# A change to a kernel

A Trainium2 kernel in raw Bass. Each change is traced through the code before it is run; then its result is given, and at the end why.

## The inputs

From the reference program:

~~~python
kernel_name = 'mk_perceiver_d1_seqx_r2_0ea943'
~~~

The reference program's inputs, by name, type and shape:

~~~text
x: float32 [2, 512, 512]
ctx_2048: float32 [2, 8192, 1024]
mask_BxS2_if0: int32 [2, 8192]
L0_xattn_W_in: float32 [512, 512]
L0_xattn_b_in: float32 [512]
L0_xattn_g_res: float32 [512]
L0_xattn_g_init: float32 [1024]
L0_attn_w_qkv: float32 [512, 1536]
L0_attn_b_qkv: float32 [1536]
L0_attn_w_out: float32 [512, 512]
L0_attn_b_out: float32 [512]
L0_ffn_Wg: float32 [512, 8]
L0_ffn_W1: float32 [8, 512, 1024]
L0_ffn_b1: float32 [8, 1024]
L0_ffn_W2: float32 [8, 1024, 512]
L0_ffn_b2: float32 [8, 512]
~~~

## The kernel

This version passes the check below. Parts that the changes do not touch are left out, as marked.

~~~python
import math
from contextlib import ExitStack
import concourse.bass as bass
from concourse import mybir
F32 = mybir.dt.float32
F32R = mybir.dt.float32r
BF16 = mybir.dt.bfloat16
I32 = mybir.dt.int32
U32 = mybir.dt.uint32
ALU = mybir.AluOpType
ACT = mybir.ActivationFunctionType
AX = mybir.AxisListType
P = 128
B, L, D = 2, 512, 512
T = B * L
NT = T // P
LT = L // P
DC = D // P
# ... lines 19 to 21 left out
HEADS, HD = D // 32, 32
# ... lines 23 to 27 left out
ORDER = [b * (L // P) + i for b in range(B) for i in range(AROWS // P)] + \
        [b * (L // P) + i for b in range(B) for i in range(AROWS // P, L // P)]
E, H = 8, 1024
HC = H // P
# ... lines 32 to 35 left out
SLOT_TILES = 2 * T // P + E - 1
FULL_TILES = 2 * T // P
LATE = SLOT_TILES - FULL_TILES
TC = SLOT_TILES + 1
WQ = 4
WCOLS = DC * H + HC * D
QCOLS = WCOLS // WQ
def perceiver_layer(nc, x_in, ctx_in, lens_in, w_in, b_in, g_res, g_init, w_qkv, b_qkv, w_out, b_out,
                    w_gate, w1, b1, w2, b2, out):
    x_rows = x_in.rearrange("b (i p) d -> p (b i) d", p=P)
    with ExitStack() as ctx:
        def sem(name):
            return ctx.enter_context(nc.semaphore(name))
# ... lines 49 to 51 left out
        banks = [t[:] for t in banks_lo] + [head_banks[:, h, :] for h in range(4)] + [t[:] for t in banks_hi]
        BASE = 16512
        K = 1024
        def place(name, shape, dtype, at):
            return nc.alloc_sbuf_tensor_at(name, shape, dtype, offset=BASE + at)
        x_res = place("x_res", [P, NT, D], F32, 0)
        SMALL, RAW, MID, BIG = 16 * K, 27 * K, 43 * K, 79 * K
# ... lines 59 to 68 left out
        ident = small("ident", [P, P], F32)
        before = small("before", [P, P], F32)
# ... lines 71 to 90 left out
        patches = place("patches", [P, B * LT, D], F32, BIG + 32 * K)
        decay = place("decay", [P, B * LT, L], F32, BIG + 48 * K)
        w_in_sb = place("w_in_sb", [P, DC, D], F32, BIG + 64 * K)
        w_inT_hi = place("w_inT_hi", [P, DC, D], F32R, BIG + 72 * K)
        w_inT_lo = [place(f"w_inT_lo{k}", [P, D], F32R, at) for k, at in
# ... lines 96 to 98 left out
        hn = place("hn", [P, 2, D], F32, BIG + 84 * K)
# ... lines 100 to 108 left out
        plug = place("plug", [P, B, L], F32, BIG + 103 * K)
        ones_f = place("ones_f", [P, L], F32, BIG + 107 * K)
        gap = place("gap", [P, 2, L], F32, BIG + 109 * K)
        blocks = place("blocks", [16, B, 16, 32], BF16, BIG + 113 * K)
        b_in_row = place("b_in_row", [P, D], F32, BIG + 126 * K)
        g_init_row = place("g_init_row", [P, D], F32, BIG + 117 * K)
# ... lines 115 to 118 left out
        wq_raw = [place(f"wq_raw{k}", [P, 3 * D], F32, at) for k, at in
                  enumerate((RAW, RAW + 6 * K, MID + 24 * K, MID + 30 * K))]
        b_v_row = small("b_v_row", [P, D], F32)
        b_out_row = small("b_out_row", [P, D], F32)
# ... lines 123 to 126 left out
        wq_hi = place("wq_hi", [P, DC, 3 * D], F32R, BIG)
        wq_lo = place("wq_lo", [P, DC, 3 * D], F32R, BIG + 88 * K)
        xn = place("xn", [P, 2, D], F32, BIG + 24 * K)
# ... lines 130 to 142 left out
        w_out_sb = place("w_out_sb", [P, DC, D], F32, MID + 16 * K)
        w_out_hi = [place(f"w_out_hi{k}", [P, D], F32R, BIG + at * K) for k, at in enumerate((32, 34, 124, 126))]
        w_out_lo = place("w_out_lo", [P, DC, D], F32R, MID + 16 * K)
        v_sb = place("v_sb", [P, B * AT, D], F32, MID + 24 * K)
        w_gate_sb = small("w_gate_sb", [P, DC, E], F32)
        x3 = place("x3", [P, 2, D], F32, MID + 24 * K)
# ... lines 149 to 205 left out
        tile_used = small("tile_used", [1, TC], I32)
        late_count = small("late_count", [1, LATE], I32)
        slot_token = small("slot_token", [P, TC], I32)
        slot_add = small("slot_add", [P, TC], I32)
        late_scrap = small("late_scrap", [1, LATE, 8], F32)
# ... lines 211 to 215 left out
        x_gath = place("x_gath", [P, 2, D], F32, MID + 32 * K)
        xT_hi = place("xT_hi", [P, DC, P], F32R, MID)
        xT_lo = place("xT_lo", [P, DC, P], F32R, MID + 2 * K)
        h_sb = place("h_sb", [P, H], F32, MID + 4 * K)
        hT_hi = place("hT_hi", [P, HC, P], F32R, MID + 8 * K)
        hT_lo = place("hT_lo", [P, HC, P], F32R, MID + 12 * K)
        b1_row = place("b1_row", [P, 2, H], F32, MID + 16 * K)
        b2_row = place("b2_row", [P, 2, D], F32, MID + 24 * K)
        y_sb = place("y_sb", [P, 2, D], F32, MID + 28 * K)
        y_late = place("y_late", [P, LATE, D], F32, 0)
        w_hi = place("w_hi", [P, 2 * WCOLS], F32R, BIG)
        w_lo = place("w_lo", [P, 2 * WCOLS], F32R, BIG + 64 * K)
        x3_dram = nc.dram_tensor("x3_rows", (T + P, D), F32, kind="Internal").ap()
        sum_dram = nc.dram_tensor("sum_rows", (T + (LATE + 1) * P, D), F32, kind="Internal").ap()
# ... lines 230 to 259 left out
        out_stored = [sem("out_stored0"), sem("out_stored1")]
# ... lines 261 to 263 left out
        route_consts, gap2_ready, gap2_exp, ranks_asked, ranked, casts_ready, cast_done, tables_ready, routed = (
            sem(n) for n in ("route_consts", "gap2_ready", "gap2_exp", "ranks_asked", "ranked", "casts_ready",
                             "cast_done", "tables_ready", "routed"))
        scores_asked, scores_cast, scored = sem("scores_asked"), sem("scores_cast"), sem("scored")
        raw_loaded, hi_split, lo_split = sem("raw_loaded"), sem("hi_split"), sem("lo_split")
        raw_loaded = [raw_loaded, sem("raw_loaded1")]
        b1_loaded = [sem("b1_loaded0"), sem("b1_loaded1")]
        b2_loaded = [sem("b2_loaded0"), sem("b2_loaded1")]
        picked, gathered = sem("picked"), [sem("gathered0"), sem("gathered1")]
        xg_turned, xT_hi_ready, xT_lo_ready, up_done, h_ready, h_turned2, hT_hi_ready, hT_lo_ready, down_done = (
            sem(n) for n in ("xg_turned", "xT_hi_ready", "xT_lo_ready", "up_done", "h_ready", "h_turned2",
                             "hT_hi_ready", "hT_lo_ready", "down_done"))
        y_added, y_scaled = sem("y_added"), sem("y_scaled")
        y_stored = [sem("y_stored0"), sem("y_stored1")]
        x2_stored = sem("x2_stored")
# ... lines 279 to 285 stand in the diff
            def __init__(self, eng, done):
                self.eng, self.done, self.count = eng, done, 0
            def step(self, ins):
                ins.then_inc(self.done, 1)
                self.count += 1
            def join(self):
                self.eng.wait_ge(self.done, self.count)
            def then(self, ins):
                self.step(ins)
                self.join()
        def unit_bank(b, u):
            return (0, 1, 6)[((2 * DC + AT) * b + u) % 3]
        def group_of(n):
            return n // (NWIN * DC), n // NWIN % DC, n % NWIN
# ... lines 300 to 309 stand in the diff
            for k in range(LATE):
                count = eng.value_load(late_count[0:1, bass.ds(k, 1)], min_val=16, max_val=32)
                eng.nop(nofuse=True)
                eng.wait_ge(late_stored[k], count)
                eng.nop(nofuse=True)
        @block.sync
        def _(sp):
            def w_quarter(e, q):
                if q < 2:
                    return w1[bass.ds(e, 1), q * 2 * P:(q + 1) * 2 * P, :].rearrange("a (k p) n -> p (a k) n", p=P)
                return w2[bass.ds(e, 1), (q - 2) * 4 * P:(q - 1) * 4 * P, :].rearrange("a (k p) n -> p (a k) n", p=P)
            def load_quarter(e, q):
                n = H if q < 2 else D
                sp.dma_start(w_raw[:, q % 2, :].rearrange("p (k n) -> p k n", n=n),
                             w_quarter(e, q)).then_inc(raw_loaded[q % 2], 16)
# ... lines 325 to 329 left out
            for b in range(B):
                sp.dma_start(ctx_sb[:, b * LT:(b + 1) * LT, :],
                             ctx_in[b, 0:L, :].rearrange("(k p) d -> p k d", p=P)).then_inc(ctx_loaded[b], 16)
# ... lines 333 to 338 left out
            for i in range(NT):
                sp.wait_ge(x2_ready, i + 1)
                sp.dma_start(sum_dram[i * P:(i + 1) * P, :], x_res[:, i, :]).then_inc(x2_stored, 16)
                sp.wait_ge(x3_ready, i + 1)
                sp.dma_start(x3_dram[i * P:(i + 1) * P, :], x3[:, i % 2, :]).then_inc(x3_stored[i % 2], 16)
                if i == 0:
                    for k in range(LATE + 1):
                        sp.dma_start(sum_dram[T + k * P:T + (k + 1) * P, :], x_res[:, 0, :]).then_inc(x2_stored, 16)
                    sp.dma_start(x3_dram[T:T + P, :], x_res[:, 0, :]).then_inc(x2_stored, 16)
                if i in (1, 2, 6, 7):
                    n = (1, 2, 6, 7).index(i)
                    sp.wait_ge(hi_split, n + 1)
                    sp.wait_ge(lo_split, n + 1)
                    load_quarter((n + 2) // WQ, (n + 2) % WQ)
            def load_b1(t, r, first=False):
# ... lines 354 to 365 stand in the diff
                load = sp.value_load(tile_loads[0:1, bass.ds(t, 1)], min_val=0, max_val=1)
                e = sp.value_load(tile_next[0:1, bass.ds(t, 1)], min_val=0, max_val=E - 1)
                e_after = sp.value_load(tile_after[0:1, bass.ds(t, 1)], min_val=0, max_val=E - 1)
                sp.wait_ge(hi_split, WQ * t + WQ)
                sp.wait_ge(lo_split, WQ * t + WQ)
                sp.nop(nofuse=True)
                with sp.If(load == 1):
                    for q in range(WQ):
                        sp.wait_ge(hi_split, WQ * t + WQ + q + 1)
                        sp.wait_ge(lo_split, WQ * t + WQ + q + 1)
                        load_quarter(e if q < 2 else e_after, q % 2 + 2 if q < 2 else q - 2)
                with sp.Else():
                    for q in range(2):
                        sp.sem_inc(raw_loaded[q], 32)
                sp.nop(nofuse=True)
            sp.wait_ge(tables_ready, 1)
            for r in range(2):
                sp.wait_ge(x3_stored[r], 16 * NT // 2)
            load_b1(0, 0, True)
            load_b2(0, 0, True)
            def tile(t, r, first=False):
                load_b1(t + 1, 1 - r, first)
# ... lines 388 to 402 stand in the diff
            sp.wait_ge(out_stored[1], 16)
        @block.gpsimd
        def _(pool):
            pool.memset(ident[:], 0.0).then_inc(consts, 1)
            pool.memset(before[:], 1.0).then_inc(consts, 1)
            pool.memset(ones_bf[:], 1.0).then_inc(consts, 1)
            pool.memset(lnb[:], LOGP).then_inc(consts, 1)
            pool.memset(ones_f[:], 1.0).then_inc(consts, 1)
            pool.memset(diag16[:], 0.0).then_inc(consts, 1)
            pool.wait_ge(consts, 6)
            pool.affine_select(out=ident[:], in_=ident[:], compare_op=ALU.not_equal, fill=1.0, base=0,
                               pattern=[[-1, P]], channel_multiplier=1).then_inc(consts2, 1)
            pool.affine_select(out=before[:], in_=before[:], compare_op=ALU.is_gt, fill=0.0, base=0,
                               pattern=[[1, P]], channel_multiplier=-1).then_inc(consts2, 1)
            pool.affine_select(out=diag16[:], in_=diag16[:], compare_op=ALU.not_equal, fill=1.0, base=0,
# ... lines 418 to 448 left out
            pool.iota(late_place[:], [[1, TC]], base=-(FULL_TILES - 1), channel_multiplier=0, **exact).then_inc(route_consts, 1)
            for k in range(LATE):
# ... lines 451 to 453 left out
            def gather(t, r, first=False):
                if not first:
                    pool.wait_ge(xg_turned, t - 1)
                pool.tensor_copy(gather_at[r][:], slot_token[:, bass.ds(t, 1)]).then_inc(picked, 1)
                pool.wait_ge(picked, t + 1)
                pool.nop(nofuse=True)
                pool.indirect_dma_start(out=x_gath[:, r, :], out_offset=None, in_=x3_dram,
                                        in_offset=bass.IndirectOffsetOnAxis(ap=gather_at[r][:].bitcast(U32), axis=0)
                                        ).then_inc(gathered[r], 16)
            def pick_score(t, r, first=False):
                if not first:
                    pool.wait_ge(y_scaled, t - 1)
                pool.tensor_copy(score_col[:, r:r + 1], slot_score[:, bass.ds(t, 1)]).then_inc(score_picked, 1)
            def add_rows(t, r, first=False):
                pool.wait_ge(y_scaled, t + 1)
                pool.tensor_copy(add_at[r][:], slot_add[:, bass.ds(t, 1)]).then_inc(placed, 1)
                pool.wait_ge(placed, t + 1)
                if not first:
                    pool.wait_ge(y_stored[1 - r], 16 * (t // 2 + r))
                pool.nop(nofuse=True)
                pool.indirect_dma_start(out=sum_dram, out_offset=bass.IndirectOffsetOnAxis(ap=add_at[r][:].bitcast(U32), axis=0),
                                        in_=y_sb[:, r, :], in_offset=None, compute_op=ALU.add).then_inc(y_stored[r], 16)
            pool.wait_ge(routed, 1)
            pool.wait_ge(x2_stored, 16 * (NT + LATE + 2))
            for r in range(2):
                pool.wait_ge(x3_stored[r], 16 * NT // 2)
            gather(0, 0, True)
            gather(1, 1, True)
            pool.wait_ge(scored, 1)
            pick_score(0, 0, True)
            pick_score(1, 1, True)
# ... lines 485 to 490 stand in the diff
                for r in range(2):
                    gather(2 * j + r, r)
                    pick_score(2 * j + r - 1, 1 - r)
                    add_rows(2 * j + r - 3, 1 - r)
            def late_gather(t):
                pool.wait_ge(xg_turned, t - 1)
                pool.indirect_dma_start(out=x_gath[:, t % 2, :], out_offset=None, in_=x3_dram,
                                        in_offset=bass.IndirectOffsetOnAxis(ap=slot_token[:, t:t + 1].bitcast(U32), axis=0)
# ... lines 499 to 504 stand in the diff
                if k > 0:
                    pool.wait_ge(late_stored[k - 1], before_it)
                    pool.nop(nofuse=True)
                else:
                    for r in range(2):
                        pool.wait_ge(y_stored[r], 16 * (FULL_TILES // 2))
                pool.indirect_dma_start(out=sum_dram, out_offset=bass.IndirectOffsetOnAxis(ap=slot_add[:, t:t + 1].bitcast(U32), axis=0),
                                        in_=y_late[:, k, :], in_offset=None, compute_op=ALU.add).then_inc(late_stored[k], 16)
            pool.wait_ge(late_ready, 1)
            for t in range(FULL_TILES, FULL_TILES + 3):
                late_gather(t)
                if t == FULL_TILES:
                    pick_score(t - 1, 1)
                add_rows(t - 3, (t - 3) % 2)
            for t in range(FULL_TILES + 3, SLOT_TILES):
                late_gather(t)
                late_add(t - 3 - FULL_TILES)
            for k in range(LATE - 3, LATE):
                late_add(k)
        @block.scalar
        def _(act):
            act.dma_start(b_in_row[:], b_in.partition_broadcast(P)).then_inc(rows_loaded, 16)
            act.dma_start(g_init_row[:], g_init[0:D].partition_broadcast(P)).then_inc(rows_loaded, 16)
            act.dma_start(g_res_col[:], g_res.rearrange("(k p) -> p k", p=P), allow_slow_non_contiguous=True).then_inc(rows_loaded, 16)
            act.dma_start(b_qk_col[:], b_qkv[0:2 * D].rearrange("(k p) -> p k", p=P),
                          allow_slow_non_contiguous=True).then_inc(cols_loaded, 16)
            act.dma_start(w_gate_sb[:], w_gate.rearrange("(k p) e -> p k e", p=P)).then_inc(gate_loaded, 16)
            act.dma_start(b_v_row[:], b_qkv[2 * D:3 * D].partition_broadcast(P)).then_inc(cols_loaded, 16)
# ... lines 533 to 570 left out
            def scale_ctx(first, end):
                act.wait_ge(ctx_scale, 1)
                for i in ORDER[first:end]:
                    act.activation(patches[:, i, :], ctx_sb[:, i, 0:D], ACT.Copy,
# ... lines 575 to 650 left out
            def split_hi(base, q, n):
                act.wait_ge(raw_loaded[q % 2], 16 * (2 * n + q // 2) + 16)
                act.activation(w_hi[:, bass.ds(base + q * QCOLS, QCOLS)], w_raw[:, q % 2, :], ACT.Copy).then_inc(hi_split, 1)
# ... lines 654 to 666 left out
            def take_x(t, r):
                act.wait_ge(xg_turned, t + 1)
                act.activation(xT_hi[:].rearrange("p k t -> p (k t)"), banks[5], ACT.Copy).then_inc(xT_hi_ready, 1)
            def take_h(t):
                act.wait_ge(h_turned2, t + 1)
                for a in range(2):
                    last = act.activation(hT_hi[:, 4 * a:4 * a + 4, :].rearrange("p k t -> p (k t)"), banks[2 + a],
                                          ACT.Relu)
                last.then_inc(hT_hi_ready, 1)
            def give_late(t):
                k = t - FULL_TILES
                act.wait_ge(y_added, t + 1)
                act.wait_ge(scored, 1)
                act.activation(y_late[:, k, :], y_late[:, k, :], ACT.Copy, scale=slot_score[:, t:t + 1]).then_inc(y_scaled, 1)
            def give_y(t, r):
                if isinstance(t, int) and t >= FULL_TILES:
                    return give_late(t)
# ... lines 684 to 693 stand in the diff
                    split_next(1)
                    if not last:
                        take_x(t + 1, 1 - r)
                    if not first:
                        give_y(t - 1, 1 - r)
# ... lines 699 to 711 stand in the diff
                    split_hi(base, q, t + 1)
                act.wait_ge(hi_split, WQ * t + WQ)
                act.nop(nofuse=True)
                with act.If(load == 1):
                    base = act.snap((e % 2) * WCOLS)
# ... lines 717 to 729 stand in the diff
            with act.Fori(0, FULL_TILES // 2 - 1) as j:
# ... lines 731 to 741 stand in the diff
            dve.wait_ge(consts, 6)
            dve.wait_ge(lens_loaded, 16)
            own.then(dve.tensor_copy(lens_f[:], lens_i[:].rearrange("p b j -> p (b j)")))
            for b in range(B):
                dve.tensor_tensor_scan(within[:, b, :], ones_f[:, 0:NJ], lens_f[:, b * NJ:(b + 1) * NJ], 0.0,
                                       ALU.mult, ALU.add).then_inc(lens_scanned, 1)
            for i in range(NT):
                if i % LT == 0:
                    dve.wait_ge(x_loaded[i // LT], 16)
                own.step(dve.bn_stats(bn[:, i, :], x_res[:, i, :]))
            own.join()
            for i in range(NT):
                own.step(dve.bn_aggr(mv[:, i, :], bn[:, i, :]))
            own.join()
            dve.tensor_scalar(var_eps[:], mv[:, :, 1], LN_EPS, None, ALU.add).then_inc(var_ready, 1)
# ... lines 757 to 762 left out
            own.then(dve.tensor_scalar(wrap[:], bidx[:], 0.0, float(L), ALU.is_lt, ALU.mult))
# ... lines 764 to 906 left out
            def split_lo(base, q, n):
                dve.wait_ge(raw_loaded[q % 2], 16 * (2 * n + q // 2) + 16)
                dve.wait_ge(hi_split, WQ * n + q + 1)
                dve.tensor_tensor(w_lo[:, bass.ds(base + q * QCOLS, QCOLS)], w_raw[:, q % 2, :],
                                  w_hi[:, bass.ds(base + q * QCOLS, QCOLS)].bitcast(F32), ALU.subtract).then_inc(lo_split, 1)
# ... lines 912 to 954 left out
            down = down8[:].unsqueeze(1).to_broadcast([P, NT, E])
            for c in range(2):
                own.then(dve.tensor_reduce(top[c][:], logit[:], AX.X, ALU.max))
                own.then(dve.tensor_tensor(eq[:], logit[:], over_e(top[c][:]), ALU.is_equal))
                own.then(dve.tensor_tensor(eq[:], eq[:], down, ALU.mult))
                own.then(dve.tensor_reduce(rank_key[:], eq[:], AX.X, ALU.max))
                own.then(dve.tensor_tensor(pick[:, c], down, over_e(rank_key[:]), ALU.is_equal))
# ... lines 962 to 969 left out
            dve.sem_inc(ranks_asked, 1)
# ... lines 971 to 983 left out
            own.step(dve.tensor_scalar(pad_row[:, 0:1], token_row[:], float(T), None, ALU.add))
            own.step(dve.tensor_scalar(pad_row[:, 1:2], token_row[:], -1.0, float(-T), ALU.mult, ALU.add))
# ... lines 986 to 1002 left out
            dve.sem_inc(casts_ready, 1)
# ... lines 1004 to 1011 left out
            own.then(dve.tensor_scalar(tile_used[:], tile_e[0:1, :], float(E), None, ALU.is_lt))
# ... lines 1013 to 1020 left out
            dve.sem_inc(tables_ready, 1)
            own.step(dve.tensor_scalar(late_count[:], tile_used[:, FULL_TILES:SLOT_TILES], 16, 16, ALU.mult, ALU.add))
            own.step(dve.tensor_scalar(late_place[:], late_place[:], 0.0, float(P), ALU.max, ALU.mult))
            own.join()
            dve.sem_inc(late_ready, 1)
            own.then(dve.scalar_tensor_tensor(pad_shift[:], slot_token[:], float(T), late_place[:], ALU.is_ge, ALU.mult))
            dve.tensor_tensor(slot_add[:], pad_shift[:], slot_token[:], ALU.add).then_inc(adds_placed, 1)
            left = score[:].rearrange("p c i -> p (c i)")
            for n in range(3):
                own.then(dve.tensor_copy(score_part[n][:], left))
                if n < 2:
                    own.then(dve.tensor_tensor(score_left[n][:], left, score_part[n][:], ALU.subtract))
                    left = score_left[n][:]
# ... lines 1034 to 1037 left out
            dve.sem_inc(scores_asked, 1)
# ... lines 1039 to 1042 left out
            def take_x(t):
                dve.wait_ge(xT_hi_ready, t + 1)
                dve.tensor_tensor(xT_lo[:].rearrange("p k t -> p (k t)"), banks[5],
                                  xT_hi[:].rearrange("p k t -> p (k t)").bitcast(F32), ALU.subtract).then_inc(xT_lo_ready, 1)
            def take_h(t, r):
                dve.wait_ge(up_done, t + 1)
                dve.wait_ge(b1_loaded[r], 16 * (t // 2) + 16)
                for a in range(2):
                    last = dve.tensor_tensor(h_sb[:, a * 512:(a + 1) * 512], banks[a],
                                             b1_row[:, r, a * 512:(a + 1) * 512], ALU.add)
                last.then_inc(h_ready, 1)
            def take_hT(t):
                dve.wait_ge(hT_hi_ready, t + 1)
                for a in range(2):
                    last = dve.scalar_tensor_tensor(hT_lo[:, 4 * a:4 * a + 4, :].rearrange("p k t -> p (k t)"),
                                                    banks[2 + a], 0.0,
                                                    hT_hi[:, 4 * a:4 * a + 4, :].rearrange("p k t -> p (k t)").bitcast(F32),
                                                    ALU.max, ALU.subtract)
                last.then_inc(hT_lo_ready, 1)
            def take_y(t, r, first=False):
# ... lines 1063 to 1077 stand in the diff
                    split_next(1)
                    take_h(t, r)
                    if not last:
                        take_x(t + 1)
                    if not begin:
                        take_y(t - 1, 1 - r, first)
# ... lines 1084 to 1099 stand in the diff
                    split_lo(base, q, t + 1)
                dve.wait_ge(lo_split, WQ * t + WQ)
                dve.nop(nofuse=True)
                with dve.If(load == 1):
                    base = dve.snap((e % 2) * WCOLS)
# ... lines 1105 to 1117 stand in the diff
            tile(1, 1, first=True)
            tile(2, 0, first=True)
            with dve.Fori(1, FULL_TILES // 2 - 1) as j:
# ... lines 1121 to 1129 stand in the diff
            pe.wait_ge(lens_scanned, 2)
            pe.matmul(banks[0][:, 0:B], before[:], within[:, :, NJ - 1], start=True, stop=True).then_inc(prefix_done, 1)
            pe.wait_ge(w_in_loaded, 16)
            for k in range(DC):
                for j in range(DC):
                    last = pe.transpose(banks[(1, 2, 5, 6)[k]][:, j * P:(j + 1) * P], w_in_sb[:, j, k * P:(k + 1) * P], ident[:])
                last.then_inc(w_in_turned, 1)
            def turn_h(n):
                pe.wait_ge(normed, n + 1)
                if n >= 2:
                    pe.wait_ge(hnT_lo_ready, n - 1)
                for k in range(DC):
                    last = pe.transpose(banks[3 + n % 2][:, k * P:(k + 1) * P], hn[:, n % 2, k * P:(k + 1) * P], ident[:])
                last.then_inc(h_turned, 1)
            def embed(n):
# ... lines 1145 to 1162 left out
            def turn_xn(m):
# ... lines 1164 to 1168 left out
                for k in range(DC):
                    last = pe.transpose(banks[3 + m % 2][:, k * P:(k + 1) * P], xn[:, m % 2, k * P:(k + 1) * P], ident[:])
# ... lines 1171 to 1224 left out
            def project_v(b, i):
                m = b * AT + i
                free_unit_bank(b, 2 * DC + i)
                for k in range(DC):
                    for n, (w, xt) in enumerate(part_pairs):
                        last = pe.matmul(banks[unit_bank(b, 2 * DC + i)], xt[:, k, m * P:(m + 1) * P],
                                         w[:, k, 2 * D:3 * D], start=(k == 0 and n == 0), stop=(k == DC - 1 and n == 2))
# ... lines 1232 to 1244 left out
            def turn_max(b):
# ... lines 1246 to 1248 left out
                for q in range(2):
                    last = pe.transpose(banks[7][:, q * P:(q + 1) * P],
                                        max_row[:, b, q].rearrange("p h s x -> p (h s x)"), ident[:])
# ... lines 1252 to 1303 left out
            def turn_x3(i):
# ... lines 1305 to 1307 left out
                for k in range(DC):
                    last = pe.transpose(banks[3 + i % 2][:, k * P:(k + 1) * P], x3[:, i % 2, k * P:(k + 1) * P], ident[:])
# ... lines 1310 to 1335 left out
                    turn_x3(i - 2)
                gate(i - 3)
            pe.wait_ge(ranks_asked, 1)
            pe.matmul(banks[7][:, 0:(NT + 1) * E], ones_bf[:], earlier.rearrange("p i e -> p (i e)"), start=True,
                      stop=False)
            pe.matmul(banks[7][:, 0:NT * E], before_bf[:], chosen.rearrange("p i e -> p (i e)"), start=False,
                      stop=True).then_inc(ranked, 1)
            pe.wait_ge(casts_ready, 1)
            for n in range(2 * NT):
                last = pe.matmul(banks[6][:, 0:3 * TC], lo_hot[:, n, :], cast_token[:, n].rearrange("p a t -> p (a t)"),
                                 start=(n == 0), stop=(n == 2 * NT - 1))
            last.then_inc(cast_done, 1)
            def cast_scores():
                pe.wait_ge(scores_asked, 1)
                for n in range(2 * NT):
# ... lines 1351 to 1447 stand in the diff
            up(0, True)
            turn_x(1, 1)
            turn_hidden(0, True)
            tile(1, 1, first=True)
            tile(2, 0)
            with pe.Fori(1, FULL_TILES // 2 - 1) as j:
# ... lines 1454 to 1462 stand in the diff
        'L0_ffn_W2', 'L0_ffn_b2']
def kernel(**inputs):
    import numpy as _np
    import concourse.bacc as _bacc
    from concourse import mybir as _mybir
    from concourse.bass_utils import run_bass_kernel_spmd as _run
    nc = _bacc.Bacc("TRN2", target_bir_lowering=False, num_devices=1)
    arrays, args = {}, []
    for name in _INS:
        a = _np.ascontiguousarray(inputs[name])
        arrays[f"in_{name}_dram"] = a
        args.append(nc.dram_tensor(f"in_{name}_dram", a.shape, _mybir.dt.from_np(a.dtype), kind="ExternalInput").ap())
    args.append(nc.dram_tensor("out_0_dram", (B, L, D), _mybir.dt.float32, kind="ExternalOutput").ap())
    perceiver_layer(nc, *args)
    r = _run(nc, [arrays], core_ids=[0])
    return r.results[0]["out_0_dram"]
~~~

## The check

Each version is built for the chip and then run in the instruction-level simulator with its race detector on. The run must end, and the outputs must be finite and agree with the reference within bounds. A version can fail by a data race, a semaphore race, a deadlock, NaN or inf, wrong values, a read of memory that it has not written, or a refusal by the build. The simulator fills memory that was never written with NaN and refuses most reads of bytes that still belong to an earlier tile. The race detector takes semaphore waits and drains, with what follows from them, as order. Queue order serves between TensorE's matmuls and transposes, except in the row-tile case below; on another engine it does not order a compute instruction's write after an earlier compute instruction's read, whatever the distance. It also counts as data races, when nothing orders them, two engines on one PSUM bank and 32-partition quadrant, reads included; two matmuls from different row tiles of one tiling mode into one bank and quadrant; and two Pool instructions in which different Q7 cores both read or both write the same 16 partitions, the cores being counted from each operand's start partition. A wait on an engine's compute instruction covers its earlier compute instructions. Most reads of SBUF or PSUM bytes last written under another tensor's name are refused, padding included.

## Change 1, to the kernel above

~~~diff
--- before.py
+++ after.py
@@ -279,7 +279,7 @@
         gate_loaded, score_picked = sem("gate_loaded"), sem("score_picked")
         down_half = sem("down_half")
         placed = sem("placed")
-        adds_placed, late_ready = sem("adds_placed"), sem("late_ready")
+        adds_placed, late_ready, late_cleared = sem("adds_placed"), sem("late_ready"), sem("late_cleared")
         late_stored = [sem(f"late_stored{k}") for k in range(LATE)]
         block = ctx.enter_context(nc.Block())
         class Steps:
@@ -300,10 +300,10 @@
         def out_slot(n):
             b, g, w = group_of(n)
             return 4 * (NWIN * b + w) + g
-        def pass_on(eng, count, n):
+        def pass_on(eng, count, n, by):
             eng.wait_ge(count, n)
             eng.nop(nofuse=True)
-            eng.sem_inc(count, 1)
+            eng.sem_inc(count, by)
         def wait_for_filled(eng):
             for r in range(2):
                 eng.wait_ge(y_stored[r], 16 * (FULL_TILES // 2))
@@ -354,12 +354,18 @@
                 e = sp.value_load(tile_expert[0:1, bass.ds(t, 1)], min_val=0, max_val=E - 1)
                 if not first:
                     sp.wait_ge(h_ready, t - 1)
+                if isinstance(t, int) and t > FULL_TILES:
+                    sp.nop(nofuse=True)
+                    sp.wait_ge(b1_loaded[r], 16 * (t // 2))
                 sp.dma_start(b1_row[:, r, :], b1[bass.ds(e, 1), :].rearrange("a n -> (a n)").partition_broadcast(P)
                              ).then_inc(b1_loaded[r], 16)
             def load_b2(t, r, first=False):
                 e = sp.value_load(tile_expert[0:1, bass.ds(t, 1)], min_val=0, max_val=E - 1)
                 if not first:
                     sp.wait_ge(y_added, t - 1)
+                if isinstance(t, int) and t > FULL_TILES:
+                    sp.nop(nofuse=True)
+                    sp.wait_ge(b2_loaded[r], 16 * (t // 2))
                 sp.dma_start(b2_row[:, r, :], b2[bass.ds(e, 1), :].rearrange("a n -> (a n)").partition_broadcast(P)
                              ).then_inc(b2_loaded[r], 16)
             def load_next_expert(t):
@@ -388,15 +394,14 @@
                 load_next_expert(t)
                 load_b2(t + 1, 1 - r, first)
             tile(0, 0, first=True)
-            with sp.Fori(0, (SLOT_TILES - 3) // 2) as j:
+            with sp.Fori(0, FULL_TILES // 2 - 1) as j:
                 for r in (1, 0):
                     tile(2 * j + 2 - r, r)
-            tile(SLOT_TILES - 2, 1)
+            for t in range(FULL_TILES - 1, SLOT_TILES - 1):
+                tile(t, t % 2)
             load_next_expert(SLOT_TILES - 1)
             for q in range(2):
                 sp.wait_ge(raw_loaded[q], 32 * SLOT_TILES + 48)
-            wait_for_filled(sp)
-            sp.dma_start(out[0], sum_dram[0:L, :]).then_inc(out_stored[0], 16)
             for k in range(LATE):
                 sp.wait_ge(late_stored[k], 32)
             sp.wait_ge(out_stored[0], 16)
@@ -485,6 +490,8 @@
             gather(2, 0)
             gather(3, 1)
             pick_score(2, 0)
+            for k in range(LATE):
+                pool.memset(y_late[:, k, :], 0.0).then_inc(late_cleared, 1)
             pool.wait_ge(adds_placed, 1)
             add_rows(0, 0, True)
             with pool.Fori(2, FULL_TILES // 2) as j:
@@ -499,6 +506,7 @@
                                         ).then_inc(gathered[t % 2], 16)
             def late_add(k):
                 t = FULL_TILES + k
+                pool.wait_ge(late_cleared, LATE)
                 if k > 0:
                     before_it = pool.value_load(late_count[0:1, bass.ds(k, 1)], min_val=16, max_val=32)
                 pool.wait_ge(y_scaled, t + 1)
@@ -684,10 +692,8 @@
                 act.wait_ge(y_added, t + 1)
                 act.wait_ge(score_picked, t + 1)
                 act.activation(y_sb[:, r, :], y_sb[:, r, :], ACT.Copy, scale=score_col[:, r:r + 1]).then_inc(y_scaled, 1)
-            def tile(t, r, first=False, last=False, spare=False):
+            def tile(t, r, first=False, last=False):
                 load = act.value_load(tile_loads[0:1, bass.ds(t, 1)], min_val=0, max_val=1)
-                if spare:
-                    used = act.value_load(tile_used[0:1, bass.ds(t, 1)], min_val=0, max_val=1)
                 e = act.value_load(tile_next[0:1, bass.ds(t, 1)], min_val=0, max_val=E - 1)
                 def work(split_next):
                     split_next(0)
@@ -699,13 +705,6 @@
                     take_h(t)
                     split_next(2)
                     split_next(3)
-                def pass_tile():
-                    if not last:
-                        act.wait_ge(xg_turned, t + 2)
-                        pass_on(act, xT_hi_ready, t + 1)
-                    give_y(t - 1, 1 - r)
-                    act.wait_ge(h_turned2, t + 1)
-                    pass_on(act, hT_hi_ready, t)
                 def split(q):
                     if not first:
                         act.wait_ge((up_done, up_done, down_half, down_done)[q], t)
@@ -717,13 +716,25 @@
                     work(split)
                 with act.Else():
                     act.sem_inc(hi_split, WQ)
-                    if spare:
-                        with act.If(used == 1):
-                            work(lambda q: None)
-                        with act.Else():
-                            pass_tile()
+                    work(lambda q: None)
+                act.nop(nofuse=True)
+            def late_tiles(t):
+                used = act.value_load(tile_used[0:1, bass.ds(t, 1)], min_val=0, max_val=1)
+                act.nop(nofuse=True)
+                with act.If(used == 1):
+                    tile(t, t % 2, last=(t == SLOT_TILES - 1))
+                    if t + 1 < SLOT_TILES:
+                        late_tiles(t + 1)
                     else:
-                        work(lambda q: None)
+                        give_y(t, t % 2)
+                with act.Else():
+                    left = SLOT_TILES - t
+                    give_y(t - 1, 1 - t % 2)
+                    pass_on(act, hi_split, WQ * t + WQ, WQ * left)
+                    if left > 1:
+                        pass_on(act, xT_hi_ready, t + 1, left - 1)
+                    pass_on(act, hT_hi_ready, t, left)
+                    pass_on(act, y_scaled, t, left)
                 act.nop(nofuse=True)
             take_x(0, 0)
             tile(0, 0, first=True)
@@ -731,11 +742,10 @@
                 for r in (1, 0):
                     tile(2 * j + 2 - r, r)
             tile(FULL_TILES - 1, 1)
-            for t in range(FULL_TILES, SLOT_TILES):
-                tile(t, t % 2, last=(t == SLOT_TILES - 1), spare=True)
-            give_y(SLOT_TILES - 1, 0)
+            late_tiles(FULL_TILES)
             wait_for_filled(act)
-            act.dma_start(out[1], sum_dram[L:T, :]).then_inc(out_stored[1], 16)
+            for b in range(B):
+                act.dma_start(out[b], sum_dram[b * L:(b + 1) * L, :]).then_inc(out_stored[b], 16)
         @block.vector
         def _(dve):
             own = Steps(dve, vector_step)
@@ -1063,15 +1073,14 @@
                 dve.wait_ge(down_done, t + 1)
                 dve.wait_ge(b2_loaded[r], 16 * (t // 2) + 16)
                 if isinstance(t, int) and t >= FULL_TILES:
+                    dve.wait_ge(late_cleared, LATE)
                     dve.tensor_tensor(y_late[:, t - FULL_TILES, :], banks[4], b2_row[:, r, :], ALU.add).then_inc(y_added, 1)
                     return
                 if not first:
                     dve.wait_ge(y_stored[r], 16 * (t // 2))
                 dve.tensor_tensor(y_sb[:, r, :], banks[4], b2_row[:, r, :], ALU.add).then_inc(y_added, 1)
-            def tile(t, r, first=False, last=False, begin=False, spare=False):
+            def tile(t, r, first=False, last=False, begin=False):
                 load = dve.value_load(tile_loads[0:1, bass.ds(t, 1)], min_val=0, max_val=1)
-                if spare:
-                    used = dve.value_load(tile_used[0:1, bass.ds(t, 1)], min_val=0, max_val=1)
                 e = dve.value_load(tile_next[0:1, bass.ds(t, 1)], min_val=0, max_val=E - 1)
                 def work(split_next):
                     split_next(0)
@@ -1084,16 +1093,6 @@
                     take_hT(t)
                     split_next(2)
                     split_next(3)
-                def pass_tile():
-                    dve.wait_ge(up_done, t + 1)
-                    dve.wait_ge(b1_loaded[r], 16 * (t // 2) + 16)
-                    pass_on(dve, h_ready, t)
-                    if not last:
-                        dve.wait_ge(xT_hi_ready, t + 2)
-                        pass_on(dve, xT_lo_ready, t + 1)
-                    take_y(t - 1, 1 - r, first)
-                    dve.wait_ge(hT_hi_ready, t + 1)
-                    pass_on(dve, hT_lo_ready, t)
                 def split(q):
                     if not begin:
                         dve.wait_ge((up_done, up_done, down_half, down_done)[q], t)
@@ -1105,13 +1104,26 @@
                     work(split)
                 with dve.Else():
                     dve.sem_inc(lo_split, WQ)
-                    if spare:
-                        with dve.If(used == 1):
-                            work(lambda q: None)
-                        with dve.Else():
-                            pass_tile()
+                    work(lambda q: None)
+                dve.nop(nofuse=True)
+            def late_tiles(t):
+                used = dve.value_load(tile_used[0:1, bass.ds(t, 1)], min_val=0, max_val=1)
+                dve.nop(nofuse=True)
+                with dve.If(used == 1):
+                    tile(t, t % 2, last=(t == SLOT_TILES - 1))
+                    if t + 1 < SLOT_TILES:
+                        late_tiles(t + 1)
                     else:
-                        work(lambda q: None)
+                        take_y(t, t % 2)
+                with dve.Else():
+                    left = SLOT_TILES - t
+                    take_y(t - 1, 1 - t % 2)
+                    pass_on(dve, lo_split, WQ * t + WQ, WQ * left)
+                    if left > 1:
+                        pass_on(dve, xT_lo_ready, t + 1, left - 1)
+                    pass_on(dve, h_ready, t, left)
+                    pass_on(dve, hT_lo_ready, t, left)
+                    pass_on(dve, y_added, t, left)
                 dve.nop(nofuse=True)
             take_x(0)
             tile(0, 0, begin=True)
@@ -1121,9 +1133,7 @@
                 for r in (1, 0):
                     tile(2 * j + 2 - r, r)
             tile(FULL_TILES - 1, 1)
-            for t in range(FULL_TILES, SLOT_TILES):
-                tile(t, t % 2, last=(t == SLOT_TILES - 1), spare=True)
-            take_y(SLOT_TILES - 1, 0)
+            late_tiles(FULL_TILES)
         @block.tensor
         def _(pe):
             pe.wait_ge(consts2, 6)
@@ -1351,97 +1361,83 @@
                     last = pe.matmul(banks[7][:, 0:3 * TC], lo_hot[:, n, :], cast_score[:, n].rearrange("p a t -> p (a t)"),
                                      start=(n == 0), stop=(n == 2 * NT - 1))
                 last.then_inc(scores_cast, 1)
-            def when_used(used, done, n, products, skipped):
-                pe.wait_ge(done, n)
-                pe.nop(nofuse=True)
-                with pe.If(used == 1):
-                    products()
-                with pe.Else():
-                    for count in skipped:
-                        pe.sem_inc(count, 1)
-                pe.nop(nofuse=True)
-            def turn_x(t, r, first=False, used=None):
+            def turn_x(t, r, first=False):
                 pe.wait_ge(gathered[r], 16 * (t // 2) + 16)
                 if not first:
                     pe.wait_ge(xT_lo_ready, t)
-                def turns():
-                    for k in range(DC):
-                        last = pe.transpose(banks[5][:, k * P:(k + 1) * P], x_gath[:, r, k * P:(k + 1) * P], ident[:])
-                    last.then_inc(xg_turned, 1)
-                if used is None:
-                    turns()
-                else:
-                    when_used(used, xg_turned, t, turns, (xg_turned,))
-            def is_used(t):
-                return pe.value_load(tile_used[0:1, bass.ds(t, 1)], min_val=0, max_val=1)
-            def up(t, first=False, used=None):
+                for k in range(DC):
+                    last = pe.transpose(banks[5][:, k * P:(k + 1) * P], x_gath[:, r, k * P:(k + 1) * P], ident[:])
+                last.then_inc(xg_turned, 1)
+            def up(t, first=False):
                 s = 0 if first else half_of(t)
                 pe.wait_ge(xT_lo_ready, t + 1)
                 if not first:
                     pe.wait_ge(h_ready, t)
-                def products():
-                    for k in range(DC):
-                        if k % 2 == 0:
-                            pe.wait_ge(hi_split, WQ * t + 1 + k // 2)
-                            pe.wait_ge(lo_split, WQ * t + 1 + k // 2)
-                        for x_part, w_parts in ((xT_hi, (w_hi, w_lo)), (xT_lo, (w_hi,))):
-                            for a in range(2):
-                                for w in w_parts:
-                                    last = pe.matmul(banks[a], x_part[:, k, :],
-                                                     w[:, bass.ds(s + k * H + a * 512, 512)],
-                                                     start=(k == 0 and x_part is xT_hi and w is w_hi),
-                                                     stop=(k == DC - 1 and x_part is xT_lo))
-                    last.then_inc(up_done, 1)
-                if used is None:
-                    products()
-                else:
-                    when_used(used, up_done, t, products, (up_done,))
-            def down(t, first=False, spare=False):
-                used = is_used(t) if spare else None
+                for k in range(DC):
+                    if k % 2 == 0:
+                        pe.wait_ge(hi_split, WQ * t + 1 + k // 2)
+                        pe.wait_ge(lo_split, WQ * t + 1 + k // 2)
+                    for x_part, w_parts in ((xT_hi, (w_hi, w_lo)), (xT_lo, (w_hi,))):
+                        for a in range(2):
+                            for w in w_parts:
+                                last = pe.matmul(banks[a], x_part[:, k, :],
+                                                 w[:, bass.ds(s + k * H + a * 512, 512)],
+                                                 start=(k == 0 and x_part is xT_hi and w is w_hi),
+                                                 stop=(k == DC - 1 and x_part is xT_lo))
+                last.then_inc(up_done, 1)
+            def down(t, first=False):
                 s = half_of(t)
                 pe.wait_ge(hT_lo_ready, t + 1)
                 if not first:
                     pe.wait_ge(y_added, t)
-                def products():
-                    for k in range(HC):
-                        if k % 4 == 0:
-                            pe.wait_ge(hi_split, WQ * t + 3 + k // 4)
-                            pe.wait_ge(lo_split, WQ * t + 3 + k // 4)
-                        for h_part, w_parts in ((hT_hi, (w_hi, w_lo)), (hT_lo, (w_hi,))):
-                            for w in w_parts:
-                                last = pe.matmul(banks[4], h_part[:, k, :], w[:, bass.ds(s + DC * H + k * D, D)],
-                                                 start=(k == 0 and h_part is hT_hi and w is w_hi),
-                                                 stop=(k == HC - 1 and h_part is hT_lo))
-                        if k == HC // 2 - 1:
-                            last.then_inc(down_half, 1)
-                    last.then_inc(down_done, 1)
-                if spare:
-                    when_used(used, down_done, t, products, (down_half, down_done))
-                else:
-                    products()
-            def turn_hidden(t, first=False, used=None):
+                for k in range(HC):
+                    if k % 4 == 0:
+                        pe.wait_ge(hi_split, WQ * t + 3 + k // 4)
+                        pe.wait_ge(lo_split, WQ * t + 3 + k // 4)
+                    for h_part, w_parts in ((hT_hi, (w_hi, w_lo)), (hT_lo, (w_hi,))):
+                        for w in w_parts:
+                            last = pe.matmul(banks[4], h_part[:, k, :], w[:, bass.ds(s + DC * H + k * D, D)],
+                                             start=(k == 0 and h_part is hT_hi and w is w_hi),
+                                             stop=(k == HC - 1 and h_part is hT_lo))
+                    if k == HC // 2 - 1:
+                        last.then_inc(down_half, 1)
+                last.then_inc(down_done, 1)
+            def turn_hidden(t, first=False):
                 pe.wait_ge(h_ready, t + 1)
                 if not first:
                     pe.wait_ge(hT_lo_ready, t)
-                def turns():
-                    for k in range(HC):
-                        last = pe.transpose(banks[2 + k // 4][:, k % 4 * P:(k % 4 + 1) * P], h_sb[:, k * P:(k + 1) * P],
-                                            ident[:])
-                    last.then_inc(h_turned2, 1)
-                if used is None:
-                    turns()
-                else:
-                    when_used(used, h_turned2, t, turns, (h_turned2,))
+                for k in range(HC):
+                    last = pe.transpose(banks[2 + k // 4][:, k % 4 * P:(k % 4 + 1) * P], h_sb[:, k * P:(k + 1) * P],
+                                        ident[:])
+                last.then_inc(h_turned2, 1)
             def half_of(t):
                 e = pe.value_load(tile_expert[0:1, bass.ds(t, 1)], min_val=0, max_val=E - 1)
                 return pe.snap((e % 2) * WCOLS)
-            def tile(t, r, first=False, last=False, spare=False, spare_before=False):
-                used = is_used(t) if spare else None
-                up(t, used=used)
+            def tile(t, r, first=False, last=False):
+                up(t)
                 if not last:
-                    turn_x(t + 1, 1 - r, used=used)
-                down(t - 1, first, spare_before)
-                turn_hidden(t, used=used)
+                    turn_x(t + 1, 1 - r)
+                down(t - 1, first)
+                turn_hidden(t)
+            def late_tiles(t):
+                used = pe.value_load(tile_used[0:1, bass.ds(t, 1)], min_val=0, max_val=1)
+                pe.nop(nofuse=True)
+                with pe.If(used == 1):
+                    tile(t, t % 2, last=(t == SLOT_TILES - 1))
+                    if t + 1 < SLOT_TILES:
+                        late_tiles(t + 1)
+                    else:
+                        down(t)
+                with pe.Else():
+                    left = SLOT_TILES - t
+                    down(t - 1)
+                    pass_on(pe, up_done, t, left)
+                    if left > 1:
+                        pass_on(pe, xg_turned, t + 1, left - 1)
+                    pass_on(pe, h_turned2, t, left)
+                    pass_on(pe, down_half, t, left)
+                    pass_on(pe, down_done, t, left)
+                pe.nop(nofuse=True)
             pe.wait_ge(tables_ready, 1)
             cast_scores()
             turn_x(0, 0, True)
@@ -1454,9 +1450,7 @@
                 for r in (1, 0):
                     tile(2 * j + 2 - r, r)
             tile(FULL_TILES - 1, 1)
-            for t in range(FULL_TILES, SLOT_TILES):
-                tile(t, t % 2, last=(t == SLOT_TILES - 1), spare=True, spare_before=(t > FULL_TILES))
-            down(SLOT_TILES - 1, spare=True)
+            late_tiles(FULL_TILES)
     return nc
 _INS = ['x', 'ctx_2048', 'mask_BxS2_if0', 'L0_xattn_W_in', 'L0_xattn_b_in', 'L0_xattn_g_res', 'L0_xattn_g_init',
         'L0_attn_w_qkv', 'L0_attn_b_qkv', 'L0_attn_w_out', 'L0_attn_b_out', 'L0_ffn_Wg', 'L0_ffn_W1', 'L0_ffn_b1',
~~~

### Trace

**Step 1. Hunks in order.** Constants: FULL_TILES 16, LATE 7, SLOT_TILES 23.
- Semaphores: `late_cleared` is new. `pass_on` takes `by`.
- SP: waits on `b1_loaded`/`b2_loaded` before loads with t > 16; the loop is split at 15; the store of `out[0]` leaves SP.
- Pool: seven memsets of `y_late`; `late_add` waits for them.
- ACT, DVE: `pass_tile` and `spare` go; a nested `late_tiles` comes; ACT stores both outputs; late `take_y` waits on `late_cleared`.
- PE: `when_used` goes, and a nested `late_tiles` bumps five counts at once.

**Step 2. SP trip counts.** `Fori(0, 7)` runs tiles 1..14, then Python runs 15..21, then `load_next_expert(22)`. That makes 23 calls from 0 to 22, as before. The final count 32*23+48 = 784 fits: 32 per call plus the 48 loaded beforehand. `t % 2` equals r for all of them.

**Step 3. ACT counts when the first unused tile is s.** After tile s-1, `hi_split` = 4(s+1), `xT_hi_ready` = s+1 and `hT_hi_ready` = s. The Else branch runs `give_y(s-1)`, so `y_scaled` = s. The thresholds in `pass_on` are 4s+4, s+1, s and s. With left = 23-s the ends are 96, 23, 23 and 23. For s=16: 68+28 = 96 and 17+6 = 23. For s=22, left is 1 and the xT bump is skipped at 23. If all are used, tile 22 brings `hi_split` to 96 and `give_y(22)` closes the row.

**Step 4. DVE and PE counts.** DVE ends at 96 for `lo_split` and at 23 for xT_lo, h, hT_lo and y_added. PE enters Else with `up_done` s, `xg_turned` s+1 and `h_turned2` s; `down(s-1)` makes both down counts s. Each `pass_on` waits for its own engine's last real increment, so a bump cannot pass an unfinished instruction.

**Step 5. Can the Else branches block each other?** PE `down(s-1)` needs `hT_lo_ready` s, given by DVE tile s-1, and `y_added` s-1. DVE `take_y(s-1)` then needs `down_done` s, b2, and `late_cleared` when s-1 ≥ 16, or `y_stored[1]` 112 when s-1 is 15. ACT needs `y_added` s. For s=16 it also needs `score_picked` 16, which Pool gives at t=16 after `xg_turned` 15 and `y_scaled` 14. No cycle forms. All three engines read the same `tile_used`.

**Step 6. Who fills `y_late` now?** Unused tiles no longer get a product, so their `late_add` reads the memset zeros. `pool.wait_ge(late_cleared, LATE)` covers Pool's own DMA. DVE's write waits on the same count, and ACT follows through `y_added`. All 14 KiB are written under the name `y_late`.

**Step 7. Do the memsets overrun `x_res`, also at offset 0?** Pool has waited for `x2_stored` 16*17: eight row stores, eight pad stores and one x3 pad, all 17. Both `x3_stored` waits at 64 imply that every x3 was made and stored. The lines computing x3 are left out; a read of x_res for it would precede `x3_ready`. The memsets use all partitions from 0, so each Q7 core keeps its own share.

**Step 8. Bias loads after a jump.** Suppose s=17 and `h_ready` jumps to 23. Load 20 needs `h_ready` 19, already met, though load 18 was never consumed. `sp.wait_ge(b1_loaded[0], 160)` demands the ten loads 0,2,..,18. Load 17 asks for 128: eight odd loads, 1..15. The same holds for b2. The removed DVE waits are replaced here. Load 16 lacks the new wait, but `h_ready` 15 comes from real tile 14.

**Step 9. Gathers after a jump.** The removed PE path waited on `gathered[r]` even for an unused tile. `late_gather(t)` waits only for `xg_turned` t-1. PE consumes gathers through s; s+1 onward have no reader. Is gather s+3 ordered behind gather s+1, both in `x_gath[(s+1)%2]`? With s=16, gather 19 needs count 18, supplied by the bump to 23. No wait names `gathered[1]` for gather 17.

**Step 10. Does another wait cover it?** `add_rows(14)` is issued after gather 17 and `add_rows(15)` waits for its store. The Trainium skill's DMA page makes the semaphore write land only after earlier writes of each SDMA engine, which would cover 17→19, and likewise 18→20 through `y_stored`. Gather 19→21 has only `late_add(1)`, waiting `late_stored[0]` ≥ 16 when tile 17 is unused. The final wait for 32 after a single 16 from `late_add` implies another 16 from left-out lines, so a wait at 16 need not mean that the add landed. A write race is therefore real for small s. For s=19 the pair is 20→22; `late_add(2)` then waits `late_stored[1]` ≥ 32, a cover only if queue completion counts.

**Step 11. When does the pair exist?** It needs s+3 ≤ 22, so s ≤ 19. For s ≥ 20, gather 21 follows turned 19 and gather 22 follows turned 20, both real. The 2048 rows over eight experts round up by about half a tile each, giving roughly 20 used tiles. The gate data and routing lines are not printed, so s is not fixed.

**Step 12. Weight loads after the jump.** SP passes the `hi_split` waits freely. If `tile_loads` is 0 on unused tiles, it only does `sem_inc(raw_loaded[q], 32)`. The table's definition is left out, so this cannot be settled.

**Step 13. Output.** ACT stores both halves after `wait_for_filled`: `y_stored` 128 each and `late_stored[k]` at 32 for used tiles. Unused adds put zeros into pad rows. SP waits for both `out_stored`. Gathers and biases left unawaited at the end have no reader.

**Step 14. Weighing.** Counts, branches and zero filling close. The one open fault is the unawaited gather pair, met only if at most 19 tiles are used. Expected routing puts the count near 20, so a pass is more likely than a race. The riskiest new access is the memset over x_res bytes, closed by `pool.wait_ge(x2_stored, 16 * (NT + LATE + 2))` with the `x3_stored` waits.

Verdict before the run: it passes the check (chance of passing: 62 in 100).

### Result

The version failed with a semaphore race.

~~~text
SemaphoreRace: The program ends on core 0 but no engine of the core is ordered after these semaphore increments. Wait for each on core 0 before the program ends (a plain Pool drain also waits for Pool's own DMAs):
  semaphore $202 b1_loaded0: SP (I-1260) (incremented it to 192)
  semaphore $203 b1_loaded1: SP (I-1161) (incremented it to 176)
  semaphore $204 b2_loaded0: SP (I-1342) (incremented it to 192)
  semaphore $205 b2_loaded1: SP (I-1243) (incremented it to 176)
~~~

## Trying a fix

The message names the last bias loads on SP: 22 brings `b1_loaded0` and `b2_loaded0` to 16*12 = 192, and 21 brings `b1_loaded1` and `b2_loaded1` to 16*11 = 176. Loads 22 and 21 themselves wait only for 176 and 160. Before the change, `pass_tile` and `take_y` waited for both biases even of unused tiles. `late_tiles` now jumps past them, so nobody waits for these four increments. Step 13 dismissed them for having no reader, but the end needs an order too. SP must wait for 192 and 176; its tail runs whichever branch is taken. The same jump can leave gather t unordered after gather t-2 in `x_gath` when both are unused (steps 9 and 10), so `late_gather` needs the count of the earlier gathers.

~~~diff
--- before.py
+++ after.py
@@ -405,4 +405,7 @@
             for k in range(LATE):
                 sp.wait_ge(late_stored[k], 32)
+            for r in range(2):
+                sp.wait_ge(b1_loaded[r], 16 * ((SLOT_TILES + 1 - r) // 2))
+                sp.wait_ge(b2_loaded[r], 16 * ((SLOT_TILES + 1 - r) // 2))
             sp.wait_ge(out_stored[0], 16)
             sp.wait_ge(out_stored[1], 16)
@@ -502,4 +505,6 @@
             def late_gather(t):
                 pool.wait_ge(xg_turned, t - 1)
+                pool.nop(nofuse=True)
+                pool.wait_ge(gathered[t % 2], 16 * (t // 2))
                 pool.indirect_dma_start(out=x_gath[:, t % 2, :], out_offset=None, in_=x3_dram,
                                         in_offset=bass.IndirectOffsetOnAxis(ap=slot_token[:, t:t + 1].bitcast(U32), axis=0)
~~~

`(SLOT_TILES + 1 - r) // 2` gives 12 and 11, so the new waits ask for exactly 192 and 176, all of them from loads already issued. Gather t has t // 2 predecessors on its semaphore, all issued, so that wait cannot block either. Gathers 21 and 22 are Pool's own DMAs, absent from the message. A fault hidden behind the end check, in the skipped-tile counts or the weight loads, is the remaining risk, and it is modest. Chance of passing: 86 in 100.

The patched version passed the check.

The run confirms that ordering the four last bias counts satisfies the end check; the patched version was not run on a chip. It cures the fault, keeps the whole change and gives up only overlap: Pool holds a late gather until gather t-2 has landed. That hunk was not tested alone. "when both are unused" is too wide: for the first unused tile s, `turn_x(s)` still waits for its gather, so only later pairs could lack order.

## Why change 1 failed

The deciding rule comes from the message: each DMA's increment must be ordered before the program ends, whether or not anything reads the data. DVE gave that order through `take_h` or `pass_tile` for b1 and through `take_y` for b2, the latter called for every tile. The 176 on `b1_loaded1` implies that tile 21 was unused. Nothing reads the late rows, so harm on a chip is unclear (not run).

The trace in hindsight. Step 13 had the fault in hand: "Gathers and biases left unawaited at the end have no reader." It treated a missing data reader as enough and never tested the semaphore increments themselves. Step 8 called the removed DVE waits "replaced here" after checking only middle loads. SP's closing waits name only `raw_loaded`, `late_stored` and `out_stored`. Step 14 is false for the same reason: it calls the gather pair "the one open fault".

The message lists no `gathered` count. It says that a plain Pool drain also waits for Pool's own DMAs, which is likely why.

Step 10's possible pairs, gather 19 before gather 21 (at most 17 tiles used) and gather 20 before gather 22 (at most 18), are ordered in the patched version by the new wait in `late_gather`. The failing run reported no data race on them, so it does not show that they arose with these inputs. The counts in steps 2 to 6 hold. Step 6 is wrong to say that unused tiles "no longer get a product": `when_used` already skipped it before the change, and what stopped is DVE's `take_y` write of `y_late` for them.

To carry over. When a change lets consumers skip the waits for DMAs that are still issued, follow each DMA semaphore to its final value and find the wait (or, for Pool's own DMAs, the Pool drain) that orders it before the program ends, even if nothing reads the data.
